# A change to a kernel

A Trainium2 kernel in raw Bass. Each change is traced through the code before it is run; then its result is given, and at the end why.

## The inputs

From the reference program:

~~~python
kernel_name = 'mk_perceiver_d1_seqx_r2_ac9f15'
~~~

The reference program's inputs, by name, type and shape:

~~~text
x: float32 [1, 256, 2048]
ctx_4096: float32 [1, 25088, 2048]
L0_attn_Wq: float32 [2048, 64, 32]
L0_attn_bq: float32 [64, 32]
L0_attn_Wk: float32 [2048, 64, 8]
L0_attn_bk: float32 [64, 8]
L0_attn_Wv: float32 [2048, 64, 8]
L0_attn_bv: float32 [64, 8]
L0_ffn_W_base: float32 [2048, 2048]
L0_ffn_b_base: float32 [2048]
L0_ffn_W_gate: float32 [8, 2048]
L0_ffn_A: float32 [8, 16, 2048]
L0_ffn_B: float32 [8, 2048, 16]
~~~

## The kernel

This version passes the check below. Parts that the changes do not touch are left out, as marked.

~~~python
from contextlib import ExitStack
import concourse.bass as bass
from concourse import mybir
F32 = mybir.dt.float32
U32 = mybir.dt.uint32
ALU = mybir.AluOpType
ACT = mybir.ActivationFunctionType
AX = mybir.AxisListType
F32R = mybir.dt.float32r
BF16 = mybir.dt.bfloat16
P = 128
BANK = 512
LN_EPS = 1e-5
LOWEST = -3.0e38
RING = 2
X_RING = 4
PLAIN_BANK = 2
SCORE_BANK = 2
MID_BANK = 4
OUT_BANK = 6
def perceiver_block(nc, x, ctx, wq, bq, wk, bk, wv, bv, w_base, b_base, w_gate, lora_a, lora_b, out):
    _, TOK, DIM = x.shape
    KEYS = ctx.shape[1]
    DH, HEADS = bq.shape
    KVH = bk.shape[1]
    REP = HEADS // KVH
    EXPERTS, RANK, _ = lora_a.shape
    OUTF = w_base.shape[0]
    TT = TOK // P
    DC = DIM // P
    KB = 512
    KT = KB // P
    NB = KEYS // KB
    PIECES = 4
    QKC = DH * KVH
    ER = EXPERTS * RANK
    AG = ER + EXPERTS
    SCALE = 1.0 / float(DH) ** 0.5
    FB = OUTF // KB
    OCT = P // 8
    SQ = 32
    QR = P // SQ
    QF = DIM // QR
    RG = KB // SQ
    HALF = QF // 2
    CH = DC // 2
    RING_CH = 4
    RING_TR = 4
    LEAD = 3
    AHEAD = 3
    assert TT == 2 and QKC == BANK and ER == P and NB * KB == KEYS and NB % 2 == 1 and DIM == PIECES * BANK
    X_GROUPS = TT * DC // 4
    G_X0 = 0
    G_PT = G_X0 + X_GROUPS
    G_X1 = G_PT + TT * NB
    G_A = G_X1 + X_GROUPS
    G_GATE = G_A + DC // 4
    G_SUM = G_GATE + 1
    G_GSUM = G_SUM + 1
    G_OC = G_GSUM + 1
    X_START = (G_X0, G_X1)
    H_V = 0
    B_STEP = 8
    H_B = H_V + 2 * TT + B_STEP
    def h_att(o):
        return H_V + 2 * TT + o + (DC // 4 if o >= B_STEP else 0)
    PC = QKC // P
    BASE_W = FB * DC
    ALL_W = BASE_W + FB * PC
    PRE_W = DC
    STEP_W = 3
    assert OCT * STEP_W == BASE_W - PRE_W
    def by_pool(w):
        return w % 4 == 3 if w < BASE_W else w % 2 == 1
    def dve_splits(w):
        return DC * NB + sum(not by_pool(k) for k in range(w + 1))
    def pool_splits(w):
        return sum(by_pool(k) for k in range(w + 1))
    with ExitStack() as stack:
        def sem(name):
            return stack.enter_context(nc.semaphore(name))
        cursor = [(nc.sbuf_base + 63) // 64 * 64]
        def room(size):
            at = cursor[0]
            cursor[0] += (size + 31) // 32 * 32
            assert cursor[0] <= nc.sbuf_usable_end
            return at
        def put(at, name, shape, dt=F32):
            return nc.alloc_sbuf_tensor_at(name, shape, dt, offset=at)
        def sb(name, shape, dt=F32):
            size = 4
            for n in shape[1:]:
                size *= n
            return put(room(size), name, shape, dt)
        KIB = 1024
# ... lines 96 to 173 left out
        def late(name, shape, dt=F32):
            size = 4
            for n in shape[1:]:
                size *= n
            at = late_at[0]
            late_at[0] += (size + 31) // 32 * 32
            assert late_at[0] <= late_end
            return put(at, name, shape, dt)
# ... lines 182 to 205 left out
        ps = stack.enter_context(nc.psum_tensor("ps", [P, 8, BANK], F32))
        qk_dram = nc.dram_tensor("qk_dram", (2, 3, KVH, TOK, DH), BF16)
        wq_dram = nc.dram_tensor("wq_dram", (DIM, QKC), F32)
        wt_dram = nc.dram_tensor("wt_dram", (DC, P, OUTF), F32)
        wp_dram = nc.dram_tensor("wp_dram", (PC, P, OUTF), F32)
# ... lines 211 to 297 left out
            def __init__(self, i, step, off=0):
                self.i, self.step, self.off, self.parity = i, step, off, (1 + step) % 2
                self.first = isinstance(i, int) and i < 0
                self.last = isinstance(i, int) and 2 * i + 1 + step == NB - 1
                self.over = isinstance(i, int) and 2 * i + 1 + step == NB
                self.second = isinstance(i, int) and 2 * i + 1 + step == 1
            def times(self, n, plus=0):
                if isinstance(self.i, int):
                    return n * (2 * self.i + 1 + self.step) + plus
                return self.i * (2 * n) + n * (2 * self.off + 1 + self.step) + plus
        def piece_of(v, by_tiles):
            return (v % PIECES, v // PIECES) if by_tiles else (v // TT, v % TT)
        def out_bank(v, by_tiles):
            return SCORE_BANK + v - PIECES if by_tiles and v >= PIECES else OUT_BANK + v % 2
        FIRST = Turn(-1, 1)
        START = (Turn(0, 0), Turn(0, 1))
        PAIRS = (NB - 3) // 2
        WQ_PAIRS = DC // 2
        LAST_M = PAIRS - WQ_PAIRS
        assert LAST_M == OUTF // P - 1
        REST = (Turn(PAIRS, 0), Turn(PAIRS, 1))
        PIECE_AFTER = {5: 0, 7: 1, 9: 2, 11: 3, 13: 4, 15: 5}
        LATE_AFTER = {1: 6, 3: 7}
        def in_pairs(eng, work):
            with eng.Fori(1, WQ_PAIRS) as i:
                for step in range(2):
                    work(Turn(i, step))
        def in_w_pairs(eng, work):
            with eng.Fori(0, PAIRS - WQ_PAIRS) as m:
                for step in range(2):
                    work(Turn(m, step, WQ_PAIRS), m)
# ... lines 329 to 331 left out
            def load_rows(j, src):
                sp.dma_start(raw[:, j % 2], src).then_inc(raw_loaded[j], 16)
            def ctx_rows(row0, j):
                return ctx[0, bass.ds(row0, KB), j * BANK:(j + 1) * BANK].rearrange("(t p) d -> p t d", p=P)
            def load_quarters(h, src):
                for a in range(QR):
                    sp.dma_start(quart[a * SQ:(a + 1) * SQ, h], src(a)).then_inc(quart_loaded[h], 16)
            def ctx_quarter(row0, h):
                return lambda a: ctx[0, bass.ds(row0, KB), a * QF + h * HALF:a * QF + (h + 1) * HALF].rearrange(
                    "(r j) x -> j r x", j=SQ)
            def load_in_chunks(to, src, a, done):
                sp.dma_start(to.rearrange("p (c a i) -> p a c i", a=QR, i=SQ)[:, a],
                             src[:, a * QF:(a + 1) * QF].rearrange("p (c i) -> p c i", i=SQ)).then_inc(done, 16)
            def load_win(m):
                for a in range(QR):
                    sp.dma_start(win[a * SQ:(a + 1) * SQ],
                                 w_base[bass.ds(m * P, P), a * QF:(a + 1) * QF].rearrange("(r j) x -> j r x", j=SQ)
                                 ).then_inc(win_loaded, 16)
            def store_turned(m, k):
                sp.wait_ge(win_turned, m * 5 + k + 1)
                if k < 4:
                    to, of = wt_dram[4 * k:4 * k + 4, :, bass.ds(m * P, P)], stages[k % 2]
                else:
                    to, of = wp_dram[:, :, bass.ds(m * P, P)], stage2
                sp.dma_start(to.rearrange("c p o -> p c o"), of[:].rearrange("p (c o) -> p c o", c=4)).then_inc(wt_stored[k], 16)
# ... lines 357 to 364 left out
            def next_quarters(turn, h, src):
                sp.wait_ge(chunk_transposed, turn.times(DC, CH * (h + 1)))
                load_quarters(h, src)
# ... lines 368 to 406 left out
            def load_expert(e):
                sp.dma_start(b_nat[:, :, e * RANK:(e + 1) * RANK],
                             lora_b[e].rearrange("(o p) r -> p o r", p=P)).then_inc(b_loaded, 16)
# ... lines 410 to 412 left out
            def load_w_rows(j, src):
                for a in range(QR):
                    sp.dma_start(w_rows[j][a * SQ:(a + 1) * SQ], src[a][:, 4 * j:4 * j + 4, :]).then_inc(w_rows_loaded[j], 16)
# ... lines 416 to 448 left out
            def store_qk(n, w, of):
                for t in range(TT):
                    sp.wait_ge(qk_split, TT * n + t + 1)
                    sp.dma_start(qk_dram[w, :, :, t * P:(t + 1) * P].rearrange("s g m d -> m (s g) d"),
                                 of[:, t].rearrange("p s (g d) -> p (s g) d", d=DH)).then_inc(qk_stored, 16)
            def heads_back(w, to, parts):
                sp.wait_ge(qk_stored, TT * (2 - w) * 16)
                for k, part in enumerate(parts):
                    for t in range(TT):
                        at = P // TT * t + KVH * k
                        sp.dma_start(to[at:at + KVH], qk_dram[w, part, :, t * P:(t + 1) * P]).then_inc(qk_back, 16)
# ... lines 460 to 490 left out
            def lo_piece(j, ready):
                pool.wait_ge(nat_hi_ready, ready)
                for t in range(KT):
                    last = pool.tensor_tensor(nat_lo[:, j, t], raw[:, j % 2, t], nat_hi[:, j, t].bitcast(F32), ALU.subtract)
                last.then_inc(nat_ready[j], 1)
            def split_block(turn, pieces=range(PIECES)):
                for j in pieces:
                    lo_piece(j, turn.times(PIECES, j + 1))
# ... lines 499 to 515 left out
            def sum_win(m):
                pool.wait_ge(win_turned, m * 5 + 4)
                pool.tensor_tensor(win4[:, :, 0], win4[:, :, 0], win4[:, :, 1], ALU.add).then_inc(win_half, 1)
                pool.tensor_tensor(win4[:, :, 2], win4[:, :, 2], win4[:, :, 3], ALU.add).then_inc(win_half, 1)
                pool.wait_ge(win_half, m * 2 + 2)
                pool.wait_ge(wt_stored[2], m * 16 + 16)
                pool.tensor_tensor(stage[:], win4[:, :, 0], win4[:, :, 2], ALU.add).then_inc(win_summed, 1)
            def w_pair(turn, m):
                if turn.step == 1:
                    sum_win(m)
                split_block(turn)
# ... lines 527 to 546 left out
            def lo_base(w):
                pool.wait_ge(chunk_hi, DC * NB + w + 1)
                pool.tensor_tensor(ch_lo[:, w % RING_CH, :], tr[:, w % RING_TR, :], ch_hi[:, w % RING_CH, :].bitcast(F32),
                                   ALU.subtract).then_inc(pool_split, 1)
# ... lines 551 to 585 left out
                    if ob == 0:
                        pool.wait_ge(x2_ready, t + 1)
                    if piece == 0:
                        pool.wait_ge(bias_loaded, 4 * 16)
                    pool.tensor_tensor(x2_b[:, t, cols], acc[:, t, cols], b_base_all[:, cols], ALU.add).then_inc(x2b_ready, 1)
        @block.scalar
        def _(act):
            def bank4(bank):
                return ps[:, bank, :].rearrange("p (a m) -> p a m", a=4)
            def hi_group(g, bank, dst, src):
                act.wait_ge(group_done, g + 1)
                act.copy(dst, src).then_inc(hi_drained, 1)
            def plain_group(h, dst):
                act.wait_ge(plain_done, h + 1)
                act.copy(dst, bank4(PLAIN_BANK + h % 2)).then_inc(plain_drained, 1)
            def hi_x_tile(g0, tile):
                for k in range(tile * X_GROUPS // TT, (tile + 1) * X_GROUPS // TT):
                    hi_group(g0 + k, k % X_RING, xt_hi[:, (k % 4) * 4:(k % 4) * 4 + 4, (k // 4) * P:(k // 4 + 1) * P],
                             bank4(k % X_RING))
            def hi_chunk(number, c):
                act.wait_ge(chunk_transposed, number + 1)
                if not isinstance(number, int) or number >= RING_CH:
                    act.wait_ge(chunk_used, number + 1 - RING_CH)
                act.copy(ch_hi[:, c % RING_CH, :], tr[:, c % RING_TR, :]).then_inc(chunk_hi, 1)
            def deviation(n, t):
                act.wait_ge(var_ready, TT * n + t + 1)
                act.activation(std[:, t:t + 1], var_eps[:, t:t + 1], ACT.Sqrt).then_inc(std_ready, 1)
            def hi_piece(j, loads, free, users):
                act.wait_ge(raw_loaded[j], loads)
                if users is not None:
                    act.wait_ge(users, free)
                act.copy(nat_hi[:, j], raw[:, j % 2]).then_inc(nat_hi_ready, 1)
            def softmax(turn, q):
                new, old = 1 - turn.parity, turn.parity
                act.wait_ge(max_ready, turn.times(TT, q + 1))
                act.activation(probs[:, q, :], ps[:, SCORE_BANK + TT * new + q, :], ACT.Exp,
                               bias=neg_max[:, new, q:q + 1],
                               accum_out=row_sum[:, q:q + 1]).then_inc(probs_ready, 1)
                act.activation(alpha[:, new, q:q + 1], neg_max[:, old, q:q + 1], ACT.Exp,
                               bias=neg_max[:, new, q:q + 1], scale=-1.0).then_inc(alpha_ready, 1)
            def probs_group(turn, q):
                hi_group(turn.times(TT, G_PT + q - TT), q, pt_hi[:, q], bank4(q))
            def row_piece(turn, j):
                hi_piece(j, turn.times(16, 16), turn.times(8, 2 * j + 2 - 8), None if turn.first else out_ready)
            def late_row_piece(turn, j):
                hi_piece(j, turn.times(16), turn.times(8, 2 * j + 2 - 16), out_ready)
            FIRST_ROWS = {4: 0, 6: 1, 13: 2, 16: 3}
            ROWS = {11: 0, 15: 1}
            def iteration(turn):
                lagging = not turn.first and not turn.second
                for c in range(LEAD, DC if turn.last else DC + LEAD):
                    hi_chunk(turn.times(DC, c), c)
                    if c == LEAD and not turn.first:
                        for q in range(TT):
                            softmax(turn, q)
                        if lagging:
                            late_row_piece(turn, 2)
                    if c in (6, 7) and not turn.first:
                        probs_group(turn, c - 6)
                    if c == 7 and lagging:
                        late_row_piece(turn, 3)
                    rows = FIRST_ROWS if turn.first else ROWS
                    if c in rows:
                        row_piece(turn, rows[c])
            for t in range(TT):
                deviation(0, t)
            for t in range(TT):
                hi_x_tile(G_X0, t)
            for c in range(LEAD):
                hi_chunk(c, c)
            iteration(FIRST)
            for turn in START:
                iteration(turn)
            in_pairs(act, iteration)
            in_w_pairs(act, lambda turn, m: iteration(turn))
            for turn in REST:
                iteration(turn)
            end = Turn(NB // 2, 0)
            for q in range(TT):
                softmax(end, q)
            late_row_piece(end, 2)
            for q in range(TT):
                probs_group(end, q)
            late_row_piece(end, 3)
            def w_piece(n, j, users, free):
                act.wait_ge(w_rows_loaded[j], 64 * (n + 1))
                act.wait_ge(users, free)
                act.copy(nat_hi[:, j], w_rows[j][:]).then_inc(nat_hi_ready, 1)
            def wk_piece(j):
                w_piece(0, j, out_ready, 8 * (NB - 1) + PIECES + j + 1)
            def next_w_piece(n, j):
                if j < PIECES - 1:
                    w_piece(n, j, w_used, (PIECES - 1) * (n - 1) + j + 1)
                else:
                    w_piece(n, j, qkv_done, TT * n)
            deviation(1, 0)
            wk_piece(0)
            wk_piece(1)
            hi_x_tile(G_X1, 0)
            wk_piece(2)
            wk_piece(3)
            deviation(1, 1)
            hi_x_tile(G_X1, 1)
            def first_parts(n, to):
                for t in range(TT):
                    act.wait_ge(qkv_done, n * TT + t + 1)
                    act.copy(to[:, t, 0].rearrange("p (g d) -> p g d", g=KVH),
                             ps[:, QKV_BANKS[n] + t, :].rearrange("p (d g) -> p g d", g=KVH)).then_inc(qk_part1, 1)
            def second_parts(n, to):
                for t in range(TT):
                    act.wait_ge(qk_rested, n * TT + t + 1)
                    act.copy(to[:, t, 1], qk_rest[:, t]).then_inc(qk_part2, 1)
            def hi_base(w):
                act.wait_ge(base_loaded[w % RING_TR], 16 * (w // RING_TR + 1))
                act.wait_ge(chunk_used, DC * NB + w + 1 - RING_CH)
                act.copy(ch_hi[:, w % RING_CH, :], tr[:, w % RING_TR, :]).then_inc(chunk_hi, 1)
            def keep_base(ob):
                act.wait_ge(base_first, ob + 1)
                if ob == 0:
                    act.wait_ge(qk_stored, 4 * 16)
                    act.wait_ge(group_done, G_GSUM + 1)
                act.activation(base_x[:, 0, ob * KB:(ob + 1) * KB], ps[:, 0, :], ACT.Copy,
                               scale=ln_b[:, 0:1]).then_inc(base_kept[0], 1)
            for j in range(PIECES - 1):
                next_w_piece(1, j)
            first_parts(0, k_nat)
            next_w_piece(1, PIECES - 1)
            second_parts(0, k_nat)
            for w in range(RING_CH):
                hi_base(w)
            for j in range(PIECES - 1):
                next_w_piece(2, j)
            next_w_piece(2, PIECES - 1)
            first_parts(1, q_nat)
            second_parts(1, q_nat)
            act.wait_ge(qkv_done, 3 * TT)
            src = ps[:, QKV_BANKS[2], :].rearrange("p (d g) -> p g d", g=KVH)
            act.copy(v_dup[:, 0, :, 0, :], src).then_inc(v_copied[0], 1)
            act.copy(v_dup[:, 0, :, 1, :], src).then_inc(v_copied[0], 1)
            def v_group(k):
                t, half = k // 2, k % 2
                act.wait_ge(plain_done, H_V + k + 1)
                for j in range(2):
                    rows, col = slice(DH * j, DH * (j + 1)), (KVH + 1) * j + 4 * half
                    tokens = bank4(PLAIN_BANK + k % 2)[rows].rearrange("p g (m j) -> p g m j", j=2)[:, :, :, j]
                    last = act.copy(v_t[rows, t, :, col:col + 4].rearrange("p m g -> p g m"), tokens)
                    if j == 1:
                        last.then_inc(plain_drained, 1)
            def exponent(o):
                act.wait_ge(att_shifted, o + 1)
                act.activation(att_e[:, o % 2, :], att_e[:, o % 2, :], ACT.Exp, scale=SCALE).then_inc(att_exped, 1)
            for w in range(RING_CH, PRE_W + RING_CH):
                hi_base(w)
                k = w - RING_CH
                if k in A_AFTER:
                    for g in A_AFTER[k]:
                        hi_group(G_A + g, G_A + g, ag_hi[:, 4 * g:4 * g + 4, 0:ER], bank4(MID_BANK + (G_A + g) % 2))
                if k == GATE_AFTER:
                    hi_group(G_GATE, G_GATE, ag_hi[:, :, ER:AG],
                             ps[:, MID_BANK + G_GATE % 2, 0:DC * EXPERTS].rearrange("p (c n) -> p c n", c=DC))
                if k == SUM_AFTER:
                    act.wait_ge(nat_ready[1], NB + 3)
                    hi_group(G_SUM, G_SUM, sum_hi[:, :, 0:ER], bank4(MID_BANK + G_SUM % 2))
                if k == GSUM_AFTER:
                    hi_group(G_GSUM, G_GSUM, sum_hi[:, :, ER:AG],
                             ps[:, MID_BANK + G_GSUM % 2, 0:PC * EXPERTS].rearrange("p (c n) -> p c n", c=PC))
                if k in V_AFTER:
                    act.wait_ge(v_zeroed, 3)
                    for g in V_AFTER[k]:
                        v_group(g)
            keep_base(0)
            exponent(0)
            def b_group(k):
                plain_group(H_B + k, b_t[:, 4 * k * P:(4 * k + 4) * P].rearrange("p (a m) -> p a m", a=4))
            def hi_then_keep(w):
                hi_base(w)
                if (w - RING_CH) % DC == DC - 1:
                    keep_base((w - RING_CH) // DC)
            for o in range(OCT + 1):
                w = PRE_W + RING_CH + STEP_W * o
                if o < OCT:
                    hi_then_keep(w)
                if o >= 1:
                    if o - 1 >= 4:
                        act.wait_ge(att_out, o - 4)
                    plain_group(h_att(o - 1), att_t[:, (o - 1) % 4])
                    if o == B_STEP:
                        for k in range(DC // 4):
                            b_group(k)
                if 1 <= o < OCT:
                    exponent(o)
                if o < OCT:
                    for k in range(1, STEP_W):
                        hi_then_keep(w + k)
            act.activation(warm[:, 0:1], ones[:, 0:1], ACT.Sqrt)
            for half in range(2):
                act.wait_ge(att_back, half + 1)
                for t in range(TT):
                    act.activation(o_nat[:, t].rearrange("p (d g) -> p g d", g=KVH)[:, 4 * half:4 * half + 4, :],
                                   ps[:, MID_BANK + half, :].rearrange("p (g t d) -> p t g d", g=4, t=TT)[:, t],
                                   ACT.Copy, accum_out=o_sum[:, t, half:half + 1]).then_inc(o_kept, 1)
            for t in range(TT):
                hi_group(G_OC + t, G_OC + t, oc_hi[:, :, t * P:(t + 1) * P], bank4(PLAIN_BANK + t))
            act.wait_ge(router_done, 1)
            for t in range(TT):
                act.activation(router_x[:, t, :], ps[:, t, 0:AG], ACT.Copy, scale=ln_b[:, t:t + 1]).then_inc(router_kept, 1)
            def base_range(first, end_):
                for w in range(BASE_W + first, BASE_W + end_):
                    hi_base(w)
            base_range(RING_CH, STD_AT)
            for t in range(TT):
                deviation(2, t)
            act.activation(warm[:, 1:2], ones[:, 0:1], ACT.Exp)
            base_range(STD_AT, EXP_AT)
            for t in range(TT):
                act.wait_ge(gate_max, 1)
                act.activation(gate_e[:, t, :], lg[:, t, :], ACT.Exp, bias=gate_m[:, t:t + 1],
                               accum_out=gate_s[:, t:t + 1]).then_inc(gate_exped, 1)
            base_range(EXP_AT, FB * PC)
            act.wait_ge(hwt_done, 1)
            act.copy(hw_t[:, :, :], ps[:, MID_BANK, 2 * P:4 * P].rearrange("p (t m) -> p t m", t=TT)).then_inc(hwt_ready, 1)
        @block.vector
        def _(dve):
            chain = [0]
            end = Turn(NB // 2, 0)
            def link(ins):
                chain[0] += 1
                ins.then_inc(dve_step, 1)
                dve.wait_ge(dve_step, chain[0])
            def bank4(bank):
                return ps[:, bank, :].rearrange("p (a m) -> p a m", a=4)
            def lo_group(g, dst, src, hi):
                dve.wait_ge(hi_drained, g + 1)
                dve.tensor_tensor(dst, src, hi.bitcast(F32), ALU.subtract).then_inc(lo_drained, 1)
            def lo_x_tile(g0, tile):
                for k in range(tile * X_GROUPS // TT, (tile + 1) * X_GROUPS // TT):
                    c, t = slice((k % 4) * 4, (k % 4) * 4 + 4), slice((k // 4) * P, (k // 4 + 1) * P)
                    lo_group(g0 + k, xt_lo[:, c, t], bank4(k % X_RING), xt_hi[:, c, t])
            def variance(t):
                link(dve.bn_aggr(mean_var[:, t, :], stats[:, t].rearrange("p a b -> p (a b)")))
                dve.tensor_scalar(var_eps[:, t:t + 1], mean_var[:, t, 1:2], LN_EPS, None, ALU.add).then_inc(var_ready, 1)
            def factors(n, tiles, last, inverse, other):
                dve.wait_ge(std_ready, TT * n + last + 1)
                link(dve.reciprocal(inverse[:, tiles], std[:, tiles]))
                link(dve.tensor_tensor(other[:, tiles], var_eps[:, tiles], inverse[:, tiles], ALU.mult))
                link(dve.tensor_tensor(inverse[:, tiles], other[:, tiles], std[:, tiles], ALU.add))
                link(dve.tensor_scalar(other[:, tiles], inverse[:, tiles], 0.5, None, ALU.mult))
                link(dve.reciprocal(inverse[:, tiles], other[:, tiles]))
            def normalise(t, src, dst):
                to = dst[:, t, :].rearrange("p (c a i) -> p a c i", a=QR, i=SQ)
                from_ = src[:, t, :].rearrange("p (a c i) -> p a c i", a=QR, i=SQ)
                dve.tensor_scalar(to, from_, mean_var[:, t, 0:1], ln_a[:, t:t + 1],
                                  ALU.subtract, ALU.mult).then_inc(xhat_ready, 1)
            for t in range(TT):
                for i in range(4):
                    if i % 2 == 0:
                        dve.wait_ge(x_loaded[t][i // 2], 16)
                    last = dve.bn_stats(stats[:, t, i, :], x_in[:, t, i * 512:(i + 1) * 512])
                link(last)
                variance(t)
            factors(0, slice(0, TT), 1, ln_a, ln_b)
            for t in range(TT):
                normalise(t, x_in, x_hat0)
            for t in range(TT):
                lo_x_tile(G_X0, t)
            def transpose_chunk(number, c, blocks):
                if not isinstance(number, int) or number >= RING_TR:
                    dve.wait_ge(chunk_split, number + 1 - RING_TR)
                if c % CH == 0:
                    dve.wait_ge(quart_loaded[c // CH % 2], blocks)
                src = quart[:, c // CH % 2].rearrange("p r (c i) -> p c r i", i=SQ)[:, c % CH]
                dve.transpose(tr[:, c % RING_TR, :].rearrange("p (r i) -> p r i", i=SQ), src).then_inc(chunk_transposed, 1)
            def lo_chunk(number, c):
                dve.wait_ge(chunk_hi, number + 1)
                dve.tensor_tensor(ch_lo[:, c % RING_CH, :], tr[:, c % RING_TR, :], ch_hi[:, c % RING_CH, :].bitcast(F32),
                                  ALU.subtract).then_inc(chunk_split, 1)
            for c in range(AHEAD):
                transpose_chunk(c, c, 16 * QR)
            for c in range(LEAD):
                lo_chunk(c, c)
                transpose_chunk(c + AHEAD, c + AHEAD, 16 * QR)
            def maximum(turn, q):
                new, old = 1 - turn.parity, turn.parity
                if q == 0:
                    dve.wait_ge(max_ready, turn.times(TT))
                    dve.wait_ge(scores_ready, turn.times(1))
                else:
                    dve.wait_ge(chunk_used, turn.times(DC))
                dve.tensor_reduce(blk_max[:, q:q + 1], ps[:, SCORE_BANK + TT * new + q, :], AX.X, ALU.max,
                                  negate=True).then_inc(blkmax_ready, 1)
                dve.wait_ge(blkmax_ready, turn.times(TT, q + 1 - TT))
                dve.tensor_tensor(neg_max[:, new, q:q + 1], neg_max[:, old, q:q + 1],
                                  blk_max[:, q:q + 1], ALU.min).then_inc(max_ready, 1)
            def rescale(turn):
                dve.wait_ge(acc_updated, turn.times(8, 2 - 8))
                dve.wait_ge(denom_ready, turn.times(1))
                dve.wait_ge(alpha_ready, turn.times(TT))
                dve.tensor_tensor(denom_s[:, :], denom[:, :], alpha[:, 1 - turn.parity, :], ALU.mult).then_inc(denom_scaled, 1)
                dve.wait_ge(denom_scaled, turn.times(1))
                dve.tensor_tensor(denom[:, :], denom_s[:, :], row_sum[:, :], ALU.add).then_inc(denom_ready, 1)
            def add_pieces(turn, vs):
                for v in vs:
                    dc, q = piece_of(v, turn.over)
                    piece = acc[:, q, dc * BANK:(dc + 1) * BANK]
                    dve.wait_ge(out_ready, turn.times(8, v + 1 - 8))
                    dve.scalar_tensor_tensor(piece, piece, alpha[:, 1 - turn.parity, q:q + 1],
                                             ps[:, out_bank(v, turn.over), :],
                                             ALU.mult, ALU.add).then_inc(acc_updated, 1)
            def add_late_piece(turn, v):
                dc, q = piece_of(v, False)
                piece = acc[:, q, dc * BANK:(dc + 1) * BANK]
                dve.wait_ge(out_ready, turn.times(8, v + 1 - 16))
                dve.scalar_tensor_tensor(piece, piece, alpha[:, turn.parity, q:q + 1], ps[:, out_bank(v, False), :],
                                         ALU.mult, ALU.add).then_inc(acc_updated, 1)
            def probs_group(turn, q):
                lo_group(turn.times(TT, G_PT + q - TT), pt_lo[:, q], bank4(q), pt_hi[:, q])
            ADD_AFTER = {9: 0, 11: 1, 13: 2, 15: 3, 17: 4}
            ADD_LATE_AFTER = {3: 5, 5: 6, 7: 7}
            def turn_win(m, k):
                if k == 0:
                    dve.wait_ge(win_loaded, m * 64 + 64)
                elif k < 4:
                    if k >= 2:
                        dve.wait_ge(wt_stored[k - 2], m * 16 + 16)
                else:
                    dve.wait_ge(win_summed, m + 1)
                if k < 4:
                    src, dst = win[:].rearrange("p r (c i) -> p c r i", i=SQ)[:, 4 * k:4 * k + 4], stages[k % 2]
                else:
                    src, dst = stage[:].rearrange("p (r c i) -> p c r i", r=4, i=SQ), stage2
                dve.transpose(dst[:].rearrange("p (c r j) -> p c r j", c=4, j=SQ), src).then_inc(win_turned, 1)
            def iteration(turn, m=None):
                lagging = not turn.first and not turn.second
                if not turn.first:
                    for q in range(TT):
                        maximum(turn, q)
                for c in range(LEAD, DC if turn.last else DC + LEAD):
                    lo_chunk(turn.times(DC, c), c)
                    n = c + AHEAD
                    if n < DC or not turn.last:
                        transpose_chunk(turn.times(DC, n), n, turn.times(16 * QR, 16 * QR * (2 if n >= DC else 1)))
                    if c == 6 and not turn.first:
                        probs_group(turn, 0)
                    if c in ADD_LATE_AFTER and lagging:
                        add_late_piece(turn, ADD_LATE_AFTER[c])
                    if c == 7 and not turn.first:
                        probs_group(turn, 1)
                        rescale(turn)
                    if c in ADD_AFTER and not turn.first:
                        add_pieces(turn, (ADD_AFTER[c],))
                    if m is not None and (turn.step, c) in TURN_AFTER:
                        turn_win(m, TURN_AFTER[turn.step, c])
            iteration(FIRST)
            for turn in START:
                iteration(turn)
            in_pairs(dve, iteration)
            in_w_pairs(dve, iteration)
            for turn in REST:
                iteration(turn, LAST_M)
            for q in range(TT):
                maximum(end, q)
            add_pieces(REST[1], (4,))
            for v in (5, 6, 7):
                add_late_piece(end, v)
            for q in range(TT):
                probs_group(end, q)
            rescale(end)
            dve.wait_ge(denom_ready, NB + 1)
            link(dve.reciprocal(denom_s[:, :], denom[:, :]))
            dve.wait_ge(x_again, 16)
            def finish_piece(v):
                dc, q = piece_of(v, True)
                cols = slice(dc * BANK, (dc + 1) * BANK)
                add_pieces(end, (v,))
                dve.wait_ge(acc_updated, 8 * (NB - 1) + 2 + v + 1)
                link(dve.scalar_tensor_tensor(acc[:, q, cols], acc[:, q, cols], denom_s[:, q:q + 1], x_nat[:, q, cols],
                                              ALU.mult, ALU.add))
                last = dve.bn_stats(stats[:, q, dc, :], acc[:, q, cols])
                if dc == PIECES - 1:
                    link(last)
# ... lines 966 to 976 left out
            def lo_w_piece(n, j):
                dve.wait_ge(nat_hi_ready, (NB + n) * PIECES + j + 1)
                dve.tensor_tensor(nat_lo[:, j], w_rows[j][:], nat_hi[:, j].bitcast(F32), ALU.subtract).then_inc(nat_ready[j], 1)
# ... lines 980 to 983 left out
            def rests(n, of):
                for t in range(TT):
                    dve.wait_ge(qk_part1, TT * n + t + 1)
                    if n > 0:
                        dve.wait_ge(qk_split, TT * (n - 1) + t + 1)
                    dve.tensor_tensor(qk_rest[:, t].rearrange("p (g d) -> p g d", g=KVH),
                                      ps[:, QKV_BANKS[n] + t, :].rearrange("p (d g) -> p g d", g=KVH),
                                      of[:, t, 0].rearrange("p (g d) -> p g d", g=KVH),
                                      ALU.subtract).then_inc(qk_rested, 1)
            def third_parts(n, of):
                for t in range(TT):
                    dve.wait_ge(qk_part2, TT * n + t + 1)
                    dve.tensor_tensor(of[:, t, 2], qk_rest[:, t], of[:, t, 1], ALU.subtract).then_inc(qk_split, 1)
            def lo_base(w):
                dve.wait_ge(chunk_hi, DC * NB + w + 1)
                dve.tensor_tensor(ch_lo[:, w % RING_CH, :], tr[:, w % RING_TR, :], ch_hi[:, w % RING_CH, :].bitcast(F32),
                                  ALU.subtract).then_inc(chunk_split, 1)
            def keep_base(ob):
                dve.wait_ge(chunk_used, DC * (NB + ob + 1))
                if ob == 0:
                    dve.wait_ge(qk_stored, 4 * 16)
                    dve.wait_ge(group_done, G_GSUM + 1)
                dve.tensor_scalar(base_x[:, 1, ob * KB:(ob + 1) * KB], ps[:, 1, :], ln_b[:, 1:2], None,
                                  ALU.mult).then_inc(base_kept[1], 1)
# ... lines 1008 to 1053 left out
            def att_norm(h):
# ... lines 1055 to 1064 left out
                dve.wait_ge(att_normed, 2 * h + 2)
            for o in range(OCT):
                if o >= 2:
                    shifted(o)
                w = PRE_W + RING_CH + STEP_W * o
                for k in range(STEP_W):
                    if not by_pool(w + k):
                        lo_base(w + k)
# ... lines 1073 to 1086 left out
            def x2_tile(t):
                dst = acc[:, t, :].rearrange("p (n j) -> p n j", j=REP)
                link(dve.tensor_tensor(dst, dst, o_nat[:, t, :].unsqueeze(2).broadcast_to([P, QKC, REP]), ALU.add))
                dve.sem_inc(x2_ready, 1)
            def x2_variance(t):
                for i in range(4):
                    last = dve.bn_stats(stats[:, t, i, :], acc[:, t, i * 512:(i + 1) * 512])
                link(last)
                variance(t)
            def lo_sum(k):
                lo_base(BASE_W + k)
# ... lines 1098 to 1143 left out
            def with_base(ob):
                for t in range(TT):
                    piece = slice(ob * KB, (ob + 1) * KB)
                    dve.wait_ge(x2b_ready, FB * t + ob + 1)
                    link(dve.scalar_tensor_tensor(x2_b[:, t, piece], base_x[:, t, piece], ln3_a[:, t:t + 1], x2_b[:, t, piece],
                                                  ALU.mult, ALU.add))
            def result(ob):
                for t in range(TT):
                    piece = slice(ob * KB, (ob + 1) * KB)
                    dve.wait_ge(base_done, TT * ob + t + 1)
                    dve.scalar_tensor_tensor(x2_b[:, t, piece], ps[:, SUM_BANKS[ob] + t, :], ln3_a[:, t:t + 1], x2_b[:, t, piece],
                                             ALU.mult, ALU.add).then_inc(y_ready, 1)
# ... lines 1156 to 1161 left out
        def _(pe):
            def product(bank, a_hi, a_lo, b_hi, b_lo, start, stop=False):
                out_ = ps[:, bank, 0:b_hi.shape[-1]]
                pe.matmul(out_, a_hi, b_hi, start=start, stop=False)
                pe.matmul(out_, a_hi, b_lo, start=False, stop=False)
                return pe.matmul(out_, a_lo, b_hi, start=False, stop=stop)
            def group(g, bank, ins, back=RING):
                if not isinstance(g, int) or g >= back:
                    pe.wait_ge(lo_drained, g + 1 - back)
                for a, src in enumerate(ins):
                    last = pe.transpose(ps[:, bank, a * P:(a + 1) * P], src, ident[:, :])
                last.then_inc(group_done, 1)
            def x_groups(n, g0, src, tiles=range(TT)):
                for k in [k for k in range(X_GROUPS) if k // 4 in tiles]:
                    if k % 4 == 0:
                        pe.wait_ge(xhat_ready, TT * n + k // 4 + 1)
                    if k == 2 and n == 1:
                        pe.wait_ge(acc_updated, 8 * (NB - 1) + 2 + PIECES + 2)
                    group(g0 + k, k % X_RING, back=k + 1 if k < X_RING else X_RING, ins=
                          [src[:, k // 4, ((k % 4) * 4 + a) * P:((k % 4) * 4 + a + 1) * P] for a in range(4)])
            def x_part(part, c, t):
                return part[:, c, t * P:(t + 1) * P]
            def plain_group(h, ins):
                if h >= 2:
                    pe.wait_ge(plain_drained, h - 1)
                for a, src in enumerate(ins):
                    last = pe.transpose(ps[:, PLAIN_BANK + h % 2, a * P:(a + 1) * P], src, ident[:, :])
                last.then_inc(plain_done, 1)
            pe.wait_ge(consts, 1)
            x_groups(0, G_X0, x_hat0)
            pe.wait_ge(lo_drained, G_X0 + X_GROUPS)
            def chunk_scores(turn, c):
                pe.wait_ge(chunk_split, turn.times(DC, c + 1))
                for q in range(TT):
                    last = product(SCORE_BANK + TT * turn.parity + q, x_part(xt_hi, c, q), x_part(xt_lo, c, q),
                                   ch_hi[:, c % RING_CH, :], ch_lo[:, c % RING_CH, :], start=(c == 0), stop=(c == DC - 1))
                    if q == 0 and c == DC - 1:
                        last.then_inc(scores_ready, 1)
                last.then_inc(chunk_used, 1)
            def probs_group(turn, q):
                pe.wait_ge(probs_ready, turn.times(TT, q + 1 - TT))
                group(turn.times(TT, G_PT + q - TT), q, [probs[:, q, a * P:(a + 1) * P] for a in range(4)])
            def weighted_piece(turn, v):
                if v == 0:
                    pe.wait_ge(lo_drained, turn.times(TT, G_PT))
                dc, q = piece_of(v, turn.over)
                pe.wait_ge(nat_ready[dc], turn.times(1))
                if not (turn.over and v >= PIECES):
                    pe.wait_ge(acc_updated, turn.times(8, v + 1 - 8))
                for t in range(KT):
                    last = product(out_bank(v, turn.over), pt_hi[:, q, t, :], pt_lo[:, q, t, :],
                                   nat_hi[:, dc, t, :], nat_lo[:, dc, t, :], start=(t == 0), stop=(t == KT - 1))
                last.then_inc(out_ready, 1)
            def late_piece(turn, v):
                dc, q = piece_of(v, False)
                pe.wait_ge(nat_ready[dc], turn.times(1, -1))
                pe.wait_ge(acc_updated, turn.times(8, v + 1 - 16))
                for t in range(KT):
                    last = product(out_bank(v, False), pt_hi[:, q, t, :], pt_lo[:, q, t, :],
                                   nat_hi[:, dc, t, :], nat_lo[:, dc, t, :], start=(t == 0), stop=(t == KT - 1))
                last.then_inc(out_ready, 1)
            def iteration(turn):
                lagging = not turn.first and not turn.second
                for c in range(DC):
                    chunk_scores(turn, c)
                    if c in LATE_AFTER and lagging:
                        late_piece(turn, LATE_AFTER[c])
                    if c in (2, 3) and not turn.first:
                        probs_group(turn, c - 2)
                    if c in PIECE_AFTER and not turn.first:
                        weighted_piece(turn, PIECE_AFTER[c])
            iteration(FIRST)
            for turn in START:
                iteration(turn)
            in_pairs(pe, iteration)
            in_w_pairs(pe, lambda turn, m: iteration(turn))
            for turn in REST:
                iteration(turn)
            end = Turn(NB // 2, 0)
            for v in (6, 7):
                late_piece(end, v)
            for q in range(TT):
                probs_group(end, q)
            for v in range(TT * PIECES - 1):
                weighted_piece(end, v)
            x_groups(1, G_X1, x_nat, tiles=(0,))
            weighted_piece(end, TT * PIECES - 1)
            bias = (side_rows[0:1, 0:QKC], side_rows[32:32 + REP, 0:QKC], side_rows[0:1, QKC:2 * QKC])
            bias_ones = (ones[0:1, :], ones[32:32 + REP, :], ones[0:1, :])
            def projection(n, c, t):
                last = product(QKV_BANKS[n] + t, x_part(xt_hi, c, t), x_part(xt_lo, c, t),
                               nat_hi[:, c // 4, c % 4, :], nat_lo[:, c // 4, c % 4, :],
                               start=False, stop=(c == DC - 1))
                if c == DC - 1:
                    last.then_inc(qkv_done, 1)
                elif c % 4 == 3 and t == TT - 1:
                    last.then_inc(w_used, 1)
            def projection_bias(n, t):
                pe.matmul(ps[:, QKV_BANKS[n] + t, :], bias_ones[n], bias[n], start=True, stop=False)
            pe.wait_ge(bias_loaded, 3 * 16)
            pe.wait_ge(acc_updated, 8 * (NB - 1) + 2 + PIECES)
            for t in range(TT):
                projection_bias(0, t)
                pe.wait_ge(lo_drained, G_X1 + X_GROUPS // TT * (t + 1))
                for c in range(DC):
                    if c % 4 == 0:
                        pe.wait_ge(nat_ready[c // 4], NB + 1)
                    projection(0, c, t)
                    if t == 0 and c == 11:
                        x_groups(1, G_X1, x_nat, tiles=(1,))
            for n in (1, 2):
                if n == 1:
                    pe.wait_ge(acc_updated, 8 * NB + 2)
                if n == 2:
                    pe.wait_ge(qk_rested, TT)
                for t in range(TT):
                    projection_bias(n, t)
                for c in range(DC):
                    if c % 4 == 0:
                        pe.wait_ge(nat_ready[c // 4], NB + n + 1)
                    for t in range(TT):
                        projection(n, c, t)
            def split_done(w):
                if by_pool(w):
                    pe.wait_ge(pool_split, pool_splits(w))
                else:
                    pe.wait_ge(chunk_split, dve_splits(w))
            def base_chunk(w):
                ob, c = w // DC, w % DC
                split_done(w)
                for t in range(TT):
                    if c == 0 and ob:
                        pe.wait_ge(base_kept[t], ob)
                    last = product(t, x_part(xt_hi, c, t), x_part(xt_lo, c, t),
                                   ch_hi[:, w % RING_CH, :], ch_lo[:, w % RING_CH, :], start=(c == 0), stop=(c == DC - 1))
                    if c == DC - 1 and t == 0:
                        last.then_inc(base_first, 1)
                last.then_inc(chunk_used, 1)
            def pair_scores(o):
                for t in range(TT):
                    for m in range(8 * o, 8 * o + 8):
                        at = slice(P // TT * t, P // TT * t + KVH * len(Q_PARTS))
                        last = pe.matmul(ps[64 * t:64 * t + DH, MID_BANK + o % 2, (m % 8) * DH:(m % 8 + 1) * DH],
                                         q_t[at, m, :], k_t[at, m, :],
                                         start=True, stop=True)
                last.then_inc(att_scores, 1)
            def chunk_cols(src, c):
                return src[:, c * P:(c + 1) * P]
            def gate_group(g, src, count):
                pe.wait_ge(lo_drained, g - 1)
                for c in range(count):
                    last = pe.transpose(ps[:, MID_BANK + g % 2, c * EXPERTS:(c + 1) * EXPERTS],
                                        chunk_cols(src[64:64 + EXPERTS], c),
                                        ident[64:64 + EXPERTS, 64:64 + EXPERTS])
                last.then_inc(group_done, 1)
            for w in range(PRE_W):
                base_chunk(w)
                if w in A_AFTER:
                    if 0 in A_AFTER[w]:
                        pe.wait_ge(a_loaded, 16 * QR)
                        pe.wait_ge(qk_rested, 2 * TT)
                    for g in A_AFTER[w]:
                        group(G_A + g, MID_BANK + (G_A + g) % 2, [chunk_cols(a_nat, 4 * g + a) for a in range(4)])
                if w == GATE_AFTER:
                    pe.wait_ge(gate_loaded, 16 * QR)
                    gate_group(G_GATE, side_rows, DC)
                if w == SUM_AFTER:
                    pe.wait_ge(a_summed, 2 * (2 + PC))
                    group(G_SUM, MID_BANK + G_SUM % 2, [chunk_cols(a_sum, a) for a in range(PC)])
                if w == GSUM_AFTER:
                    gate_group(G_GSUM, gate_sum, PC)
                if w in V_AFTER:
                    if 0 in V_AFTER[w]:
                        for t in range(TT):
                            pe.wait_ge(v_copied[t], 2)
                    for k in V_AFTER[w]:
                        t, half = k // 2, k % 2
                        plain_group(H_V + k, [v_dup[:, t, 4 * half + a].rearrange("p r e -> p (r e)") for a in range(4)])
                if w == PRE_W - 2:
                    pe.wait_ge(qk_back, 16 * TT * (len(Q_PARTS) + len(K_PARTS)))
                    pe.wait_ge(lo_drained, G_GSUM + 1)
                    pair_scores(0)
            pair_scores(1)
            def rows_out(oo):
                pe.wait_ge(plain_drained, h_att(oo) + 1)
                if oo == 8:
                    pe.wait_ge(att_normed, 2)
                for mm in range(4):
                    col = (oo % 8 // 2 * 4 + mm) * 2 * (KVH + 1)
                    for t in range(TT):
                        last = pe.matmul(ps[64 * t:64 * t + DH, OUT_BANK + oo % 2, col:col + 2 * (KVH + 1)],
                                         att_t[:, oo % 4, mm, 64 * t:64 * t + DH], v_t[:, t, 4 * oo + mm, :],
                                         start=True, stop=True)
                last.then_inc(att_out, 1)
            def router_chunks(first, end_):
                for c in range(first, end_):
                    for t in range(TT):
                        if c == 0:
                            pe.wait_ge(base_kept[t], FB)
                        last = product(t, x_part(xt_hi, c, t), x_part(xt_lo, c, t), ag_hi[:, c, :], ag_lo[:, c, :],
                                       start=(c == 0), stop=(c == DC - 1))
                    if c == DC - 1:
                        last.then_inc(router_done, 1)
            for o in range(OCT + 2):
                w = PRE_W + STEP_W * o
                if 2 <= o < OCT:
                    pe.wait_ge(att_shifted, o - 1)
                    pair_scores(o)
                if o < OCT:
                    base_chunk(w)
                if 1 <= o <= OCT:
                    pe.wait_ge(att_exped, o)
                    plain_group(h_att(o - 1), [att_e[:, (o - 1) % 2, a * P:(a + 1) * P] for a in range(4)])
                    if o == B_STEP:
                        pe.wait_ge(b_loaded, 16 * EXPERTS)
                        for k in range(DC // 4):
                            plain_group(H_B + k, [b_nat[:, 4 * k + a, :] for a in range(4)])
                if o < OCT:
                    base_chunk(w + 1)
                if o >= 2:
                    rows_out(o - 2)
                if o < OCT:
                    base_chunk(w + 2)
                if o == OCT:
                    router_chunks(0, 6)
            router_chunks(6, 12)
            pe.wait_ge(att_normed, 4)
            for g in range(KVH):
                last = pe.transpose(ps[:, MID_BANK + g // 4, (g % 4) * P:(g % 4 + 1) * P], o_norm[:, g, :], ident[:, :])
                if g % 4 == 3:
                    last.then_inc(att_back, 1)
            router_chunks(12, DC)
            pe.wait_ge(plain_drained, h_att(OCT - 1) + 1)
            for t in range(TT):
                pe.wait_ge(oc_ready, t + 1)
                group(G_OC + t, PLAIN_BANK + t, [chunk_cols(oc_nat[:, t], c) for c in range(PC)], back=t + 1)
            for t in range(TT):
                pe.wait_ge(lo_drained, G_OC + t + 1)
                if t == 0:
                    pe.wait_ge(o_kept, 2 * TT)
                for c in range(PC):
                    last = product(MID_BANK + t, x_part(oc_hi, c, t), x_part(oc_lo, c, t), sum_hi[:, c, :], sum_lo[:, c, :],
                                   start=(c == 0), stop=(c == PC - 1))
                last.then_inc(router_done, 1)
            def sum_chunks(ob):
                for c in range(PC):
                    w = BASE_W + PC * ob + c
                    split_done(w)
                    for t in range(TT):
                        last = product(SUM_BANKS[ob] + t, x_part(oc_hi, c, t), x_part(oc_lo, c, t),
                                       ch_hi[:, w % RING_CH, :], ch_lo[:, w % RING_CH, :], start=(c == 0))
                    last.then_inc(chunk_used, 1)
            def experts_out(ob):
                for t in range(TT):
                    pe.matmul(ps[:, SUM_BANKS[ob] + t, :], hw_t[:, t, :], b_t[:, ob * KB:(ob + 1) * KB],
                              start=False, stop=True).then_inc(base_done, 1)
            sum_chunks(0)
            sum_chunks(1)
            pe.wait_ge(router_kept, TT)
            sum_chunks(2)
            pe.wait_ge(hw_ready, TT)
            for t in range(TT):
                last = pe.transpose(ps[:, MID_BANK, (2 + t) * P:(3 + t) * P], hw[:, t, :], ident[:, :])
            last.then_inc(hwt_done, 1)
            pe.wait_ge(hwt_ready, 1)
            experts_out(0)
            sum_chunks(3)
            for ob in range(1, FB):
                experts_out(ob)
Q_PARTS = (0, 0, 1, 1, 0, 2)
K_PARTS = (0, 1, 0, 1, 2, 0)
QKV_BANKS = (6, 4, 6)
SUM_BANKS = (6, 2, 0, 4)
A_AFTER = {1: (0, 1), 3: (2, 3)}
GATE_AFTER = 5
SUM_AFTER = 6
GSUM_AFTER = 7
V_AFTER = {9: (0, 1), 11: (2, 3)}
TURN_AFTER = {(0, 8): 0, (0, 12): 1, (0, 16): 2, (1, 4): 3, (1, 14): 4}
X2B_AFTER = {7: (0, 1), 9: (2, 3), 11: (4, 5), 13: (6, 7)}
STD_AT = 8
EXP_AT = 11
_INS = ["x", "ctx_4096", "L0_attn_Wq", "L0_attn_bq", "L0_attn_Wk", "L0_attn_bk", "L0_attn_Wv", "L0_attn_bv",
        "L0_ffn_W_base", "L0_ffn_b_base", "L0_ffn_W_gate", "L0_ffn_A", "L0_ffn_B"]
def kernel(**inputs):
    import numpy as np
    import concourse.bacc as bacc
    from concourse.bass_utils import run_bass_kernel_spmd
    nc = bacc.Bacc("TRN2", target_bir_lowering=False, num_devices=1, dynamic_dma_scratch_size=4096)
    arrays, args = {}, []
    for name in _INS:
        a = np.ascontiguousarray(inputs[name])
        arrays[f"in_{name}_dram"] = a
        args.append(nc.dram_tensor(f"in_{name}_dram", a.shape, mybir.dt.from_np(a.dtype), kind="ExternalInput").ap())
    out = nc.dram_tensor("out_dram", inputs["x"].shape, F32, kind="ExternalOutput").ap()
    perceiver_block(nc, *args, out)
    result = run_bass_kernel_spmd(nc, [arrays], core_ids=[0])
    return result.results[0]["out_dram"]
~~~

## The check

Each version is built for the chip and then run in the instruction-level simulator with its race detector on. The run must end, and the outputs must be finite and agree with the reference within bounds. A version can fail by a data race, a semaphore race, a deadlock, NaN or inf, wrong values, a read of memory that it has not written, or a refusal by the build. The simulator fills memory that was never written with NaN and refuses most reads of bytes that still belong to an earlier tile.

## Change 1, to the kernel above

~~~diff
--- before.py
+++ after.py
@@ -763,8 +763,6 @@
                     keep_base((w - RING_CH) // DC)
             for o in range(OCT + 1):
                 w = PRE_W + RING_CH + STEP_W * o
-                if o < OCT:
-                    hi_then_keep(w)
                 if o >= 1:
                     if o - 1 >= 4:
                         act.wait_ge(att_out, o - 4)
@@ -772,6 +770,8 @@
                     if o == B_STEP:
                         for k in range(DC // 4):
                             b_group(k)
+                if o < OCT:
+                    hi_then_keep(w)
                 if 1 <= o < OCT:
                     exponent(o)
                 if o < OCT:
@@ -1367,8 +1367,6 @@
                 if 2 <= o < OCT:
                     pe.wait_ge(att_shifted, o - 1)
                     pair_scores(o)
-                if o < OCT:
-                    base_chunk(w)
                 if 1 <= o <= OCT:
                     pe.wait_ge(att_exped, o)
                     plain_group(h_att(o - 1), [att_e[:, (o - 1) % 2, a * P:(a + 1) * P] for a in range(4)])
@@ -1376,12 +1374,11 @@
                         pe.wait_ge(b_loaded, 16 * EXPERTS)
                         for k in range(DC // 4):
                             plain_group(H_B + k, [b_nat[:, 4 * k + a, :] for a in range(4)])
-                if o < OCT:
-                    base_chunk(w + 1)
                 if o >= 2:
                     rows_out(o - 2)
                 if o < OCT:
-                    base_chunk(w + 2)
+                    for k in range(STEP_W):
+                        base_chunk(w + k)
                 if o == OCT:
                     router_chunks(0, 6)
             router_chunks(6, 12)
~~~

### Trace

1. Hunks in order.
   - ACT, first: `hi_then_keep(w)` leaves the head of the `o` loop (`ch_hi`, `tr`, `base_x`, `chunk_hi`, `base_kept[0]`).
   - ACT, second: it returns behind `plain_group(h_att(o - 1), ...)` and `b_group`, before `exponent(o)`.
   - PE, first: `base_chunk(w)` leaves its place between `pair_scores(o)` and the attention `plain_group` (banks 0 and 1, `chunk_used`).
   - PE, second: `base_chunk(w + 1)` and `base_chunk(w + 2)` leave; all three now follow `rows_out(o - 2)`.
   No wait or increment disappears, and the order of the chunks among themselves is kept.

2. Does ACT still find its chunk? `hi_base(w)` waits `chunk_used, DC * NB + w + 1 - RING_CH`. With ACT's w = 20 + 3o it needs PE chunk 16 + 3o, which is PE's `base_chunk(w)` in the same trip. At o=0 neither engine has attention groups to run; chunks 16, 17, 18 release hi 20, 21, 22. That trip is plain.

3. Middle trip, o=5. PE runs `pair_scores(5)` on `att_shifted` 4, then waits `att_exped` 5, posted by `exponent(4)` in ACT trip 4. `plain_group(8)` needs `plain_drained` 7. `rows_out(3)` needs `plain_drained` h_att(3)+1 = 8, from ACT trip 4. None needs ACT's hi 35. ACT trip 5 first waits `plain_done` 9, which PE has already queued, then hi 35 for chunk 31. No cycle.

4. Can o=8 hang on the B groups? h_att(7)=11, H_B=12, so PE issues groups 11 to 15 before its chunks. Group 13 needs `plain_drained` 12, group 15 needs 14. ACT drains 11 to 15 before `hi_then_keep(44)`, which is the one needing chunk 40. With both halves moved, the drains no longer sit behind that chunk. `att_out` 4 for group 11 comes from `rows_out(3)` in PE trip 5.

5. Does a chunk find its split operand? Chunks 16+3o, 17+3o and 18+3o are hi'd at ACT (o-2, k=2), (o-1, k=0) and (o-1, k=1). DVE or Pool takes the low part in the same earlier trips. `exponent(o-1)` sits between these hi copies and needs `att_shifted` o, whose scores PE issued in trip o-1. The supply is ready ahead.

6. Bank turnover: chunk 31 is o=5, k=0, and chunk 32 waits `base_kept` 2. ACT's hi 35 runs `keep_base(1)` at once, needing only chunk 31. The DVE call lies in omitted lines, but old chunk 32 already had to precede DVE's `lo_base(36)`, so the call must come no later than that. `keep_base` waits for chunk 31, still issued before chunk 32. Chunk 47 to 48 (o=10, k=1 to 2) and chunk 63 (o=15, k=2) behave alike.

7. Can `rows_out(8)` at o=10 close a cycle through `att_normed` 2? Chunks 46 and 47 used to precede it and now follow. `att_norm` and its call are left out. `lo_base(52)` in DVE trip 10 needs chunk 48, which already followed `rows_out(8)`. So the call must stand before `lo_base(52)`. `att_normed` 2 presumably wants `att_out` 8 from `rows_out(7)`, PE trip 9, which now comes sooner. Only a call inside trip 10, after DVE begins needing chunk 46 or 47, would hang; no printed line shows that.

8. Memory. `pair_scores(o)` still comes after the transposes of `att_e` from trip o-1. The Trainium skill's TensorE page says MATMULs start and complete in program order, so `att_scores` still covers those reads. `att_t` reuse keeps `att_out >= o - 4`. `ch_hi` reuse keeps `chunk_used`. The plain banks 2 and 3 keep `plain_drained, h - 1`. Banks 0 and 1 keep `base_kept`. The move exposes no pair.

9. Last trips. At o=15, chunks 61 to 63 follow `rows_out(13)`. At o=16, ACT only drains h_att(15), and PE runs `rows_out(14)` and `router_chunks(0, 6)`, whose `base_kept` FB needs chunk 63, already issued. At o=17 only `rows_out(15)` runs.

10. Each semaphore keeps its incrementing engine and its count order, and arithmetic is unchanged. The riskiest place is `rows_out(8)` ahead of chunks 46 and 47; the earlier constraint from `lo_base(52)` nearly closes it. For the B groups, the ACT drains standing before `hi_then_keep(w)` close it. The forecast is a pass, with a small remainder for a hang in omitted DVE lines.

Verdict before the run: it passes the check (chance of passing: 87 in 100).

### Result

The version passed the check. It also gave the right result on a Trainium2 chip.

## Why change 1 passed

A near version deadlocked:

~~~text
DeadlockException: Deadlock detected!
simulate(): machine quiescent with 45 timeline(s) still parked — deadlock:
  core 0 I-1203: parked on SemWait { wait: SyncWait { sync_type: semaphore, id: 129, ant_name: Some("chunk_split"), wait_mode: sem_ge_imm, wait_value: Some(818), wait_reg: None }, receive_overhead_ns: 8 }
  core 0 I-2456: parked on SemWait { wait: SyncWait { sync_type: semaphore, id: 130, ant_name: Some("chunk_used"), wait_mode: sem_ge_imm, wait_value: Some(825), wait_reg: None }, receive_overhead_ns: 8 }
[cut]
~~~

From that version to this one:

~~~diff
--- before.py
+++ after.py
@@ -764,6 +764,4 @@
             for o in range(OCT + 1):
                 w = PRE_W + RING_CH + STEP_W * o
-                if o < OCT:
-                    hi_then_keep(w)
                 if o >= 1:
                     if o - 1 >= 4:
@@ -773,4 +771,6 @@
                         for k in range(DC // 4):
                             b_group(k)
+                if o < OCT:
+                    hi_then_keep(w)
                 if 1 <= o < OCT:
                     exponent(o)
~~~

The pass turns on trip `o == 8`. There PE queues attention group `h_att(7)` = 11 and B groups 12 to 15, and only afterwards issues `base_chunk(40)`. Inside `plain_group`, `pe.wait_ge(plain_drained, h - 1)` makes group 13 wait for count 12, so ACT must drain group 11 first. In this version ACT runs `plain_group(h_att(o - 1), ...)` and the `b_group` calls before `hi_then_keep(w)`, so the drains do not sit behind the chunk.

The near version keeps `hi_then_keep(w)` at the head of the ACT trip. With NB = 49 and DC = 16 the base count is 784, and `hi_base(44)` waits for `chunk_used` 784 + 44 + 1 - 4 = 825. That is the message's value for I-2456, and it means chunk 40. PE would issue chunk 40 only after group 13, whose drain count stands at 11. This closes the cycle. PE's own park is not in the printed part, so that half is read from code. The `chunk_split` 818 wait means chunk 44's split, 784 + 34; I-1203 is likely a left-out load reusing `tr`, parked downstream. The rule comes from the code's waits.

The trace in hindsight. The forecast was right. Step 4 decided it: group 13 needs `plain_drained` 12, and ACT drains ahead of the wait for chunk 40. Recounting the other steps gives the same numbers. One detail of step 3 is false: in ACT trip 5, `o - 1` is 4, so ACT first waits for `att_out` 1 and only then for `plain_done` 9. `rows_out(0)` in PE trip 2 gives that count, so step 3 still finds no cycle rightly. Steps 6 and 7 leaned on the left-out DVE calls of `keep_base` and `att_norm`; step 7 also presumed what `att_normed` 2 needs. The pass settles for the simulator that the left-out calls, as placed, close no cycle through `rows_out(8)`, and the chip run gave the right result too. Step 10 ranked `rows_out(8)` as riskiest, while the near version broke at the B groups of step 4.

To carry over. When chunk work on one queue is moved behind ring-limited group work, find the trip that issues more groups than the ring holds, and check that the draining engine frees them before it waits for that chunk's completion.
